# A change to a kernel

A Trainium2 kernel in raw Bass. Each change is traced through the code before it is run; then its result is given, and at the end why.

## The inputs

The reference program's inputs, by name, type and shape:

~~~text
x: float32 [50000, 128]
src: int32 [25000]
dst: int32 [25000]
edge_attr3_4x1: float32 [25000, 4, 1]
edge_attr_70: float32 [25000, 70]
L0_gnn_Wf: float32 [449, 128]
L0_gnn_bf: float32 [128]
L0_gnn_Wq: float32 [128, 128]
L0_gnn_Wk: float32 [128, 128]
L0_gnn_Wa: float32 [128, 1]
L0_gnn_Wu: float32 [128, 128]
L0_gnn_bu: float32 [128]
~~~

## The kernel

This version passes the check below. Parts that the changes do not touch are left out, as marked.

~~~python
from contextlib import ExitStack
import concourse.bass as bass
from concourse import mybir
F32 = mybir.dt.float32
F16 = mybir.dt.float16
I32 = mybir.dt.int32
ALU = mybir.AluOpType
ACT = mybir.ActivationFunctionType
N = 50000
E = 25000
D = 128
H = 4
HF = D // H
EF = 65
Q = 4
ST = Q * 128
NS = -(-E // ST)
NT = NS * Q
NP = NT * 128
HALF = NT // 2
TAIL = E - (NT - 1) * 128
ZP, ZR = 96, 11
ROWS = NS * ZP * ZR
ZK = 7
NZ = NS // ZK
assert NZ * ZK == NS
assert ROWS >= N + ST
AW = D + 4
XW = D + 1
EPS = 1e-5
C = 392
M = 128 * C
XROW = M
ZROW = M + 128
UR = ZROW + 8
B = 8
NB = C // B
CH = C // 2
SN = 512
SHIFT = 15
BIAS = 256
EP, EC = 125, 200
PAD_CODE = (N + BIAS) << SHIFT
PAD = 2.0 ** ((PAD_CODE >> 23) - 127) * (1 + (PAD_CODE & 0x7FFFFF) / 2.0 ** 23)
HI = 98
HG = 4
NHG = 2 * EC // HG
HR = 8
CODES = 25
R = 6
NCH = (N // 128) // R
NMAIN = NCH * R * 128
NREST = N - NMAIN
FLIPS = {k: 2 if k == 9 else 1 for k in range(1, 17)}
EARLY = [(k, j) for k in range(1, 10) for j in range(k - 1, -1, -1)]
PER_STEP = 9
TURN0 = len(EARLY) // PER_STEP
TURNS = 14
HIST0 = TURN0 + TURNS - 1
GROUPS = 4
HISTN = NHG // GROUPS
NSUM = 10
AHEAD = 9
def sort_before(k):
    return 1 + sum(FLIPS[i] + 2 * i + (2 if i >= 10 else 0) for i in range(1, k))
def sort_at(k):
    return k * (k - 1) // 2 % 2
# ... lines 68 to 73 left out
def build(nc, x, src, dst, e_in, ea_in, Wf, bf, Wq, Wk, Wa, Wu, bu, out):
    key_rows = nc.dram_tensor("key_rows", (NP,), I32).ap()
    agg = nc.dram_tensor("agg", (ROWS, AW), F32).ap()
    x1 = nc.dram_tensor("x1", (N, XW), F32).ap()
    edge_d = nc.dram_tensor("edge_d", (E, 8), F32).ap()
    sorted_d = nc.dram_tensor("sorted_d", (128 * SN,), F32).ap()
    row_of = nc.dram_tensor("row_of", (HI * 512,), I32).ap()
    u = [nc.dram_tensor(f"u{i}", (UR, D), F32).ap() for i in range(3)]
    total = [nc.dram_tensor(f"total{i}", (UR, D), F32).ap() for i in range(3)]
    with ExitStack() as ctx:
        def sb(name, shape, dt=F32, stage=None):
            return (stage or ctx).enter_context(nc.sbuf_tensor(name, shape, dt))
        def sem(name):
            return ctx.enter_context(nc.semaphore(name))
        psum = ctx.enter_context(nc.psum_tensor("psum", [128, 4096], F32))
# ... lines 89 to 92 left out
        after = sb("after", [128, 128])
# ... lines 94 to 99 left out
        before = sb("before", [128, Q, ST])
# ... lines 101 to 105 left out
        cont = sb("cont", [128, C])
        in_first = sb("in_first", [128, C])
        is_end = sb("is_end", [128, C])
        first_idx = sb("first_idx", [128, 1], I32)
        chain = sb("chain", [128, 128])
# ... lines 111 to 117 left out
        held = ctx.enter_context(ExitStack())
# ... lines 119 to 136 left out
        sign_lo = [sb(f"sign_lo{i}", [EP, HG, 512], F16, held) for i in range(HR)]
        four = [t[0:HI, :, :].rearrange("p g l -> p (g l)") for t in sign_lo]
        span_f, span_q, span_r = (four[i].bitcast(F32).rearrange("p (t l) -> p t l", t=2) for i in range(3))
        span_i = four[3].bitcast(I32).rearrange("p (t l) -> p t l", t=2)
        balance, cnt, cum = (four[4 + i][:, 0:1024].bitcast(F32) for i in range(3))
        row_i = four[7][:, 0:1024].bitcast(I32)
        base_sb = sb("base_sb", [HI, 1], F32, held)
# ... lines 144 to 176 left out
        hi_set, lo_set, counted, cnt_set, base_done, row_set, row_out = (sem(n) for n in (
            "hi_set", "lo_set", "counted", "cnt_set", "base_done", "row_set", "row_out"))
# ... lines 179 to 192 left out
        DECODE = HIST0 + 5
        PREFIX = HIST0 + 1 + HISTN
        with nc.Block() as block:
# ... lines 196 to 440 left out
            def _(v):
# ... lines 442 to 568 left out
                def spans():
                    v.wait_ge(base_done, 1)
                    v.tensor_copy(base_sb[:, :], side[0:HI, 0:1]).then_inc(cnt_set, 1)
                    v.wait_ge(cnt_set, 5)
                    v.tensor_scalar(span_f[:, 0, :], cum[:, :], base_sb[:, 0:1], -1.0, ALU.add, ALU.add
                                    ).then_inc(cnt_set, 1)
                    v.wait_ge(cnt_set, 6)
                    v.scalar_tensor_tensor(span_f[:, 1, :], span_f[:, 0, :], 1.0, cnt[:, :], ALU.add, ALU.subtract
                                           ).then_inc(cnt_set, 1)
                    v.wait_ge(cnt_set, 7)
                    v.tensor_scalar(span_i[:, :, :], span_f[:, :, :], 1.0 / C, None, ALU.mult).then_inc(cnt_set, 1)
                    v.wait_ge(cnt_set, 8)
                    v.tensor_copy(span_q[:, :, :], span_i[:, :, :]).then_inc(cnt_set, 1)
                    v.wait_ge(cnt_set, 9)
                    v.scalar_tensor_tensor(span_r[:, :, :], span_q[:, :, :], -float(C), span_f[:, :, :], ALU.mult, ALU.add
                                           ).then_inc(cnt_set, 1)
                    v.wait_ge(cnt_set, 10)
                    v.scalar_tensor_tensor(span_q[:, :, :], span_r[:, :, :], float(C), span_q[:, :, :], ALU.is_ge, ALU.add
                                           ).then_inc(cnt_set, 1)
                    v.tensor_scalar(span_r[:, :, :], span_r[:, :, :], 0.0, None, ALU.is_lt).then_inc(cnt_set, 1)
                    v.wait_ge(cnt_set, 12)
                    v.tensor_tensor(span_q[:, :, :], span_q[:, :, :], span_r[:, :, :], ALU.subtract).then_inc(cnt_set, 1)
                def rows_of_nodes():
                    v.wait_ge(cnt_set, 13)
                    v.tensor_tensor(span_r[:, 0, :], span_q[:, 0, :], span_q[:, 1, :], ALU.not_equal).then_inc(cnt_set, 1)
                    v.scalar_tensor_tensor(span_r[:, 1, :], span_q[:, 0, :], float(XROW), span_f[:, 0, :],
                                           ALU.add, ALU.subtract).then_inc(cnt_set, 1)
                    v.wait_ge(cnt_set, 15)
                    v.tensor_tensor(span_r[:, 1, :], span_r[:, 1, :], span_r[:, 0, :], ALU.mult).then_inc(cnt_set, 1)
                    v.wait_ge(cnt_set, 16)
                    v.tensor_tensor(span_f[:, 0, :], span_f[:, 0, :], span_r[:, 1, :], ALU.add).then_inc(cnt_set, 1)
                    v.tensor_scalar(span_r[:, 0, :], cnt[:, :], 0.0, None, ALU.is_equal).then_inc(cnt_set, 1)
                    v.wait_ge(cnt_set, 18)
                    v.tensor_scalar(span_r[:, 1, :], span_f[:, 0, :], -1.0, float(ZROW), ALU.mult, ALU.add
                                    ).then_inc(cnt_set, 1)
                    v.wait_ge(cnt_set, 19)
                    v.tensor_tensor(span_r[:, 1, :], span_r[:, 1, :], span_r[:, 0, :], ALU.mult).then_inc(cnt_set, 1)
                    v.wait_ge(cnt_set, 20)
                    v.tensor_tensor(row_i[:, :], span_f[:, 0, :], span_r[:, 1, :], ALU.add).then_inc(row_set, 1)
# ... lines 608 to 627 left out
                def chains():
                    v.wait_ge(key0_done, 1)
                    v.scalar_tensor_tensor(chain[:, :], side[:, 128:256], keyf[:, C - 1:C], after[:, :],
                                           ALU.is_equal, ALU.mult).then_inc(dec_set, 1)
                for s in range(NS):
# ... lines 633 to 653 left out
                    if s == PREFIX + 1:
                        chains()
                        spans()
                    if s == PREFIX + 2:
# ... lines 658 to 696 left out
        far_row = sb("far_row", [128, C], I32)
        wt = psum[:, 1024:1024 + C * H].rearrange("p (c h) -> p c h", h=H)
        inv_even = psum[:, 1024 + C * H:1024 + C * H + C * H // 2].rearrange("p (c h) -> p c h", h=H)
        inv_odd = sb("inv_odd", [128, C // 2, H])
        carry = bank[1][:, 0:D]
        inv_first = sb("inv_first", [128, H])
        cross_sum = sb("cross_sum", [128, D])
        held = ctx.enter_context(ExitStack())
# ... lines 705 to 710 left out
        xc = [sb(f"xc{i}", [128, R * XW], F32, held) for i in range(4)]
        ag = [sb(f"ag{i}", [128, R, AW], F32, held) for i in range(4)]
# ... lines 713 to 715 left out
        res = [sb(f"res{i}", [128, R, D], F32, held) for i in range(4)]
        normed = [sb(f"normed{i}", [128, R, XW], F32, held) for i in range(2)]
        stats = sb("stats", [128, R, 6], F32, held)
        mv = [sb(f"mv{i}", [128, R, 2], F32, held) for i in range(4)]
        log_v = [sb(f"log_v{i}", [128, R], F32, held) for i in range(2)]
        rstd = [sb(f"rstd{i}", [128, R], F32, held) for i in range(4)]
        shift = [sb(f"shift{i}", [128, R], F32, held) for i in range(4)]
        def shape(s):
            return (NREST, 1) if s == NCH else (128, R)
# ... lines 725 to 729 left out
        def norm_sems(tag):
            return (*(sem(tag + n) for n in ("res_set", "stat_set", "mv_set", "log_set", "rstd_set", "shift_set",
                                             "normed_set")), [sem(f"{tag}written{i}") for i in range(2)])
        def moments(v, s, sems):
            P, RR = shape(s)
# ... lines 735 to 743 left out
        def root(act, s, sems):
            P, RR = shape(s)
# ... lines 746 to 751 left out
        def shifts(v, s, sems):
            P, RR = shape(s)
            res_set, stat_set, mv_set, log_set, rstd_set, shift_set, normed_set, written = sems
            v.wait_ge(rstd_set, s + 1)
            v.scalar_tensor_tensor(shift[s % 4][0:P, 0:RR], mv[s % 4][0:P, 0:RR, 0], -1.0, rstd[s % 4][0:P, 0:RR],
                                   ALU.mult, ALU.mult).then_inc(shift_set, 1)
        def scale(act, s, sems, rows=None):
            P, RR = shape(s)
# ... lines 760 to 771 left out
        def put(sp, s, sems, to, w=D):
            P, RR = shape(s)
# ... lines 774 to 782 left out
        far_set, far_i_set = sem("n_far_set"), sem("n_far_i_set")
# ... lines 784 to 788 left out
        def node_sync(sp):
            for s in range(NCH + 1):
                P, RR = shape(s)
                if s >= 4:
                    sp.wait_ge(n_res, s - 3)
                sp.dma_start(xcv(s % 4, P, RR, D), chunk(x, s, D)).then_inc(chunk_in[s % 4], 16)
                sp.dma_start(ag[s % 4][0:P, 0:RR, :], chunk(agg, s, AW)).then_inc(chunk_in[s % 4], 16)
                if s >= 4:
                    put(sp, s - 4, n_sems, x1, XW)
            for s in range(NCH - 3, NCH + 1):
                put(sp, s, n_sems, x1, XW)
        def node_gpsimd(g):
            for c in range(C):
                g.indirect_dma_start(edge_s[:, c, :], None, edge_d[:, :], bass.IndirectOffsetOnAxis(
                    ap=edge_id[:, c:c + 1], axis=0)).then_inc(edge_in[c // CH], 16)
            for i in range(2):
                g.wait_ge(n_written[i], (NCH + 2 - i) // 2 * 16)
        def node_scalar(act):
            act.preload_act_table_set("natural_log_exp_and_others")
            for s in range(NCH + 4):
                if s <= NCH:
                    P, RR = shape(s)
                    act.wait_ge(chunk_in[s % 4], s // 4 * 32 + 32)
                    act.activation(decay[0:P, s % 4, 0:RR], ag[s % 4][0:P, 0:RR, D], ACT.Exp, scale=-1.0
                                   ).then_inc(decay_set, 1)
                if 2 <= s <= NCH + 2:
                    root(act, s - 2, n_sems)
                if s >= 3:
                    scale(act, s - 3, n_sems, fin_idx)
                if s <= NCH:
                    act.wait_ge(xa_turned, s + 1)
                    if s >= 1:
                        act.wait_ge(node_mm, s)
                    b = 4 * (s % 2)
                    for h in range(halves(s)):
                        c = min(RR - 4 * h, 4) * 128
                        act.copy(xa_t[:, h * 512:h * 512 + c], bank[b + h][:, 0:c]).then_inc(xa_t_set, 1)
        def node_tensor(pe):
            for s in range(NCH + 1):
                P, RR = shape(s)
                b = 4 * (s % 2)
                pe.wait_ge(xa_set, s + 1)
                for r in range(RR):
                    t = pe.transpose(bank[b + r // 4][:, r % 4 * 128:r % 4 * 128 + P], xa[0:P, r, :],
                                     ident[0:P, 0:P])
                t.then_inc(xa_turned, 1)
                if s >= 2:
                    pe.wait_ge(n_res, s - 1)
                for h in range(halves(s)):
                    c = min(RR - 4 * h, 4)
                    pe.matmul(bank[b + 2 + h][0:P, 0:c * 128], first_row[:, 0:P],
                              bu4[:, 0:c, :].rearrange("p r f -> p (r f)"), start=True, stop=False)
                pe.wait_ge(xa_t_set, s * 2 + halves(s))
                for r in range(RR):
                    o = bank[b + 2 + r // 4][0:P, r % 4 * 128:r % 4 * 128 + 128]
                    t = pe.matmul(o, xa_t[:, r * 128:r * 128 + P], wu[:, :], start=False,
                                  stop=(r % 4 == 3 or r == RR - 1))
                t.then_inc(node_mm, 1)
            pe.wait_ge(wt_set, 9)
            pe.matmul(bank[0][:, 0:H], chain[:, :], e_last[:, :], start=True, stop=True).then_inc(last_done, 1)
        def node_vector(v):
            def make_xa(s):
                P, RR = shape(s)
# ... lines 852 to 859 left out
            def make_res(s):
                P, RR = shape(s)
# ... lines 862 to 916 left out
        gx = [sb(f"gx{i}", [128, B * XW], F32, held) for i in range(4)]
        z_even = [sb(f"z_even{i}", [128, B // 2, D], F32, held) for i in range(2)]
        z_odd = [bank[i].rearrange("p (j f) -> p j f", f=D) for i in range(2)]
        shared = bank[7].rearrange("p (j f) -> p j f", f=D)
        last_z = sb("last_z", [128, D], F32, held)
        us = [sb(f"us{i}", [128, B, D], F32, held) for i in range(3)]
        tp = [sb(f"tp{i}", [128, B, D], F32, held) for i in range(3)]
        tn = [sb(f"tn{i}", [128, B, D], F32, held) for i in range(3)]
        first_u = sb("first_u", [128, D], F32, held)
        cross = sb("cross", [128, D], F32, held)
        g_in = [sem(f"h_g_in{i}") for i in range(4)]
        t_in = [sem(f"h_t_in{i}") for i in range(3)]
        u_out = [sem(f"h_u_out{i}") for i in range(3)]
        t_out = [sem(f"h_t_out{i}") for i in range(3)]
        (z_set, run_set, us_set, shared_set, tn_set, row_kept, first_in, last_kept, carried, x_set, x_out) = (
            sem("h_" + n) for n in ("z_set", "run_set", "us_set", "shared_set", "tn_set", "row_kept", "first_in",
                                    "last_kept", "carried", "x_set", "x_out"))
        def hop(h):
# ... lines 935 to 941 left out
            run0, x0 = h * C, h * 3
            t0 = (h - 1) * NB
            def slot(b, m, n):
                return n * ((NB - 1 - b % m) // m + 1) + b // m
            def rows(t, b):
                return t[0:M, :].rearrange("(p c) f -> p c f", c=C)[:, b * B:(b + 1) * B, :]
            def outs(i, n):
                return slot(i, 3, n + 1) * 16
            def by_head(t):
                return t.rearrange("p j (h f) -> p j h f", h=H)
            def per_head(w):
                return w.unsqueeze(3).to_broadcast([128, B // 2, H, HF])
            def half(t, i):
                return t.rearrange("p (j t) f -> p j t f", t=2)[:, :, i, :]
            def gxv(i):
                return gx[i][:, 0:B * width].rearrange("p (j f) -> p j f", j=B)
            with nc.Block() as block:
                @block.sync
                def _(sp):
                    if h == 0:
                        node_sync(sp)
                    for b in range(NB + 1):
                        if h and b < NB:
                            if b >= 3:
                                sp.wait_ge(tn_set, (t0 + b - 2) * 2)
                            sp.dma_start(tp[b % 3][:, :, :], rows(so_far, b)).then_inc(t_in[b % 3], 16)
                        if b >= 1:
                            k = b - 1
                            if h < 3:
                                sp.wait_ge(us_set, (done + k + 1) * 2)
                                sp.dma_start(rows(u[h], k), us[k % 3][:, :, :]).then_inc(u_out[k % 3], 16)
                            if h:
                                sp.wait_ge(tn_set, (t0 + k + 1) * 2)
                                sp.dma_start(rows(target, k), tn[k % 3][:, :, :]).then_inc(t_out[k % 3], 16)
                    sp.wait_ge(x_set, x0 + 3)
                    if h < 3:
                        sp.dma_start(u[h][XROW:XROW + 128, :], cross[:, :]).then_inc(x_out, 16)
                        for i in range(3):
                            sp.wait_ge(u_out[i], outs(i, h))
                    else:
                        sp.dma_start(target[XROW:XROW + 128, :], cross[:, :]).then_inc(x_out, 16)
                    if h:
                        for i in range(3):
                            sp.wait_ge(t_out[i], outs(i, h - 1))
                    sp.wait_ge(x_out, h * 16 + 16)
                @block.gpsimd
                def _(g):
                    if h == 0:
                        node_gpsimd(g)
                    for b in range(NB):
                        if b >= 4:
                            g.wait_ge(z_set, (done + b - 3) * 2)
                            if h == 0:
                                g.wait_ge(row_kept, b - 3)
                        for j in range(B):
                            c = b * B + j
                            if h == 0 and c % CH == 0:
                                g.wait_ge(far_i_set, c // CH + 1)
                            g.indirect_dma_start(gx[b % 4][:, j * width:(j + 1) * width], None, source[:, :],
                                                 bass.IndirectOffsetOnAxis(ap=idx[:, c:c + 1], axis=0)
                                                 ).then_inc(g_in[b % 4], 16)
                    for i in range(3):
                        if h < 3:
                            g.wait_ge(u_out[i], outs(i, h))
                        else:
                            g.wait_ge(t_out[i], outs(i, 2))
                    table = u[h] if h < 3 else target
                    g.indirect_dma_start(first_u[:, :], None, table[0:M, :],
                                         bass.IndirectOffsetOnAxis(ap=first_idx[:, 0:1], axis=0)
                                         ).then_inc(first_in, 16)
                    g.wait_ge(first_in, h * 16 + 16)
                @block.tensor
                def _(pe):
                    if h == 0:
                        node_tensor(pe)
                    pe.wait_ge(last_kept, h + 1)
                    pe.matmul(carry, chain[:, :], last_z[:, :], start=True, stop=True).then_inc(carried, 1)
                @block.scalar
                def _(act):
                    if h == 0:
                        node_scalar(act)
                    if h:
                        for b in range(NB):
                            for i in range(2):
                                n = (done + b) * 2 + i
                                act.wait_ge(us_set, n + 1)
                                if b or i:
                                    act.wait_ge(tn_set, (t0 + b) * 2 + i)
                                act.mul(shared, half(us[b % 3][:, :, :], i), share).then_inc(shared_set, 1)
                    else:
                        for b in range(NB):
                            act.wait_ge(g_in[b % 4], (slot(b, 4, h) + 1) * B * 16)
                            act.copy(far_row[:, b * B:(b + 1) * B], gxv(b % 4)[:, :, D].bitcast(I32)
                                     ).then_inc(row_kept, 1)
                @block.vector
                def _(v):
                    if h == 0:
                        node_vector(v)
                    def add_total(b, i):
                        if i == 0:
                            v.wait_ge(t_in[b % 3], slot(b, 3, h - 1) * 16 + 16)
                            if b >= 3:
                                v.wait_ge(t_out[b % 3], slot(b, 3, h - 1) * 16)
                        v.wait_ge(shared_set, (t0 + b) * 2 + i + 1)
                        v.tensor_tensor(half(tn[b % 3][:, :, :], i), shared, half(tp[b % 3][:, :, :], i), ALU.add
                                        ).then_inc(tn_set, 1)
                    for b in range(NB):
                        z = (z_even[b % 2][:, :, :], z_odd[b % 2])
                        was = z_odd[1 - b % 2]
                        v.wait_ge(g_in[b % 4], (slot(b, 4, h) + 1) * B * 16)
                        w = wt[:, b * B:(b + 1) * B, :]
                        for i in range(2):
                            v.tensor_tensor(by_head(z[i]), by_head(half(gxv(b % 4)[:, :, 0:D], i)),
                                            per_head(half(w, i)), ALU.mult).then_inc(z_set, 1)
                        if h and b >= 1:
                            add_total(b - 1, 0)
                        v.wait_ge(z_set, (done + b + 1) * 2)
                        for j in range(B):
                            c = b * B + j
                            if c == 0:
                                continue
                            prev = z[(j - 1) % 2][:, (j - 1) // 2, :] if j else was[:, B // 2 - 1, :]
                            here = z[j % 2][:, j // 2, :]
                            if c >= 2:
                                v.wait_ge(run_set, run0 + c - 1)
                            v.scalar_tensor_tensor(here, prev, cont[:, c:c + 1], here, ALU.mult, ALU.add
                                                   ).then_inc(run_set, 1)
                            if h and b >= 1 and j == 3:
                                add_total(b - 1, 1)
                        v.wait_ge(run_set, run0 + b * B + B - 1)
                        if b == NB - 1:
                            v.tensor_copy(last_z[:, :], z[1][:, B // 2 - 1, :]).then_inc(last_kept, 1)
                        if h < 3 and b >= 3:
                            v.wait_ge(u_out[b % 3], slot(b, 3, h) * 16)
                        if h and b >= 3:
                            v.wait_ge(shared_set, (t0 + b - 2) * 2)
                        cs = slice(b * B // 2, (b + 1) * B // 2)
                        for i, r in enumerate((inv_even[:, cs, :], inv_odd[:, cs, :])):
                            v.tensor_tensor(by_head(half(us[b % 3][:, :, :], i)), by_head(z[i]), per_head(r), ALU.mult
                                            ).then_inc(us_set, 1)
                    if h:
                        add_total(NB - 1, 0)
                        add_total(NB - 1, 1)
                    v.wait_ge(carried, h + 1)
                    v.tensor_tensor(cross[:, :].rearrange("p (h f) -> p h f", h=H),
                                    carry.rearrange("p (h f) -> p h f", h=H),
                                    inv_first[:, :].unsqueeze(2).to_broadcast([128, H, HF]), ALU.mult
                                    ).then_inc(x_set, 1)
                    v.wait_ge(x_set, x0 + 1)
                    v.scalar_tensor_tensor(cross_sum[:, :], cross[:, :], share, cross_sum[:, :], ALU.mult, ALU.add
                                           ).then_inc(run_set, 1)
                    v.wait_ge(first_in, h * 16 + 16)
                    v.wait_ge(run_set, run0 + C)
                    if h < 3:
                        v.tensor_tensor(cross[:, :], cross[:, :], first_u[:, :], ALU.add).then_inc(x_set, 2)
                    else:
                        v.tensor_tensor(cross[:, :], cross_sum[:, :], first_u[:, :], ALU.add).then_inc(x_set, 2)
        for h in range(4):
            hop(h)
        held.close()
        xc = [sb(f"o_xc{i}", [128, R * XW], F32, held) for i in range(4)]
        ag = [sb(f"o_ag{i}", [128, R, AW], F32, held) for i in range(4)]
        res = [sb(f"o_res{i}", [128, R, D], F32, held) for i in range(4)]
        normed = [sb(f"o_normed{i}", [128, R, D], F32, held) for i in range(2)]
        stats = sb("o_stats", [128, R, 6], F32, held)
        mv = [sb(f"o_mv{i}", [128, R, 2], F32, held) for i in range(4)]
        log_v = [sb(f"o_log_v{i}", [128, R], F32, held) for i in range(2)]
        rstd = [sb(f"o_rstd{i}", [128, R], F32, held) for i in range(4)]
        shift = [sb(f"o_shift{i}", [128, R], F32, held) for i in range(4)]
# ... lines 1111 to 1113 left out
        o_res, o_normed, o_written = o_sems[0], o_sems[6], o_sems[7]
        with nc.Block() as block:
            @block.sync
            def _(sp):
                for s in range(NCH + 1):
                    P, RR = shape(s)
                    if s >= 4:
                        sp.wait_ge(o_res, s - 3)
                    sp.dma_start(xcv(s % 4, P, RR, XW), chunk(x1, s, XW)).then_inc(o_in[s % 4], 16)
                    if s >= 4:
                        put(sp, s - 4, o_sems, out)
                for s in range(NCH - 3, NCH + 1):
                    put(sp, s, o_sems, out)
                for i in range(2):
                    sp.wait_ge(o_written[i], (NCH + 2 - i) // 2 * 16)
            @block.gpsimd
            def _(g):
                for s in range(NCH + 1):
                    P, RR = shape(s)
                    if s >= 4:
                        g.wait_ge(o_res, s - 3)
                    for r in range(RR):
                        at = fin_rest[:, :] if s == NCH else fin_idx[:, s * R + r:s * R + r + 1]
                        g.indirect_dma_start(ag[s % 4][0:P, r, 0:D], None, total[2][:, :],
                                             bass.IndirectOffsetOnAxis(ap=at, axis=0)).then_inc(o_row[s % 4], 16)
            @block.scalar
            def _(act):
                for s in range(NCH + 2):
                    if s <= NCH:
                        root(act, s, o_sems)
                    if s >= 1:
                        scale(act, s - 1, o_sems)
            @block.vector
            def _(v):
                for s in range(NCH + 2):
                    if s <= NCH:
                        P, RR = shape(s)
                        v.wait_ge(o_in[s % 4], s // 4 * 16 + 16)
                        v.wait_ge(o_row[s % 4], (s // 4 * R + RR) * 16)
                        if s >= 4:
                            v.wait_ge(o_normed, s - 3)
                        v.scalar_tensor_tensor(res[s % 4][0:P, 0:RR, :], xcv(s % 4, P, RR, XW)[:, :, 0:D], 2.0,
                                               ag[s % 4][0:P, 0:RR, 0:D], ALU.mult, ALU.add).then_inc(o_res, 1)
                        moments(v, s, o_sems)
                    if s >= 1:
                        shifts(v, s - 1, o_sems)
_INS = ['x', 'src', 'dst', 'edge_attr3_4x1', 'edge_attr_70', 'L0_gnn_Wf', 'L0_gnn_bf', 'L0_gnn_Wq', 'L0_gnn_Wk',
        'L0_gnn_Wa', 'L0_gnn_Wu', 'L0_gnn_bu']
def kernel(**inputs):
# ... lines 1163 to 1168 left out
    for name in _INS:
        a = _np.ascontiguousarray(inputs[name])
        arrays[f"in_{name}_dram"] = a
        args.append(nc.dram_tensor(f"in_{name}_dram", a.shape, _mybir.dt.from_np(a.dtype), kind="ExternalInput").ap())
    args.append(nc.dram_tensor("out_0_dram", (N, D), _mybir.dt.float32, kind="ExternalOutput").ap())
# ... lines 1174 to 1177 left out
~~~

## The check

Each version is built for the chip and then run in the instruction-level simulator with its race detector on. The run must end, and the outputs must be finite and agree with the reference within bounds. A version can fail by a data race, a semaphore race, a deadlock, NaN or inf, wrong values, a read of memory that it has not written, or a refusal by the build. The simulator fills memory that was never written with NaN and refuses most reads of bytes that still belong to an earlier tile.

## Change 1, to the kernel above

~~~diff
--- before.py
+++ after.py
@@ -30,8 +30,7 @@
 EPS = 1e-5
 C = 392
 M = 128 * C
-XROW = M
-ZROW = M + 128
+ZROW = M
 UR = ZROW + 8
 B = 8
 NB = C // B
@@ -135,11 +134,9 @@
         lo_up = sb("lo_up", [EP, 2 * EC], F32, held)
         hot_hi = [sb(f"hot_hi{i}", [EP, HG, HI], F16, held) for i in range(HR)]
         sign_lo = [sb(f"sign_lo{i}", [EP, HG, 512], F16, held) for i in range(HR)]
-        four = [t[0:HI, :, :].rearrange("p g l -> p (g l)") for t in sign_lo]
-        span_f, span_q, span_r = (four[i].bitcast(F32).rearrange("p (t l) -> p t l", t=2) for i in range(3))
-        span_i = four[3].bitcast(I32).rearrange("p (t l) -> p t l", t=2)
-        balance, cnt, cum = (four[4 + i][:, 0:1024].bitcast(F32) for i in range(3))
-        row_i = four[7][:, 0:1024].bitcast(I32)
+        four = [t[0:HI, :, :].rearrange("p g l -> p (g l)")[:, 0:1024] for t in sign_lo]
+        balance, cnt, cum, end_row, empty, to_zero = (four[i].bitcast(F32) for i in range(6))
+        row_i = four[6].bitcast(I32)
         base_sb = sb("base_sb", [HI, 1], F32, held)
         code = sb("code", [128, C], I32, held)
         first_n = sb("first_n", [128, 1], F32, held)
@@ -566,45 +563,20 @@
                     v.wait_ge(cnt_set, 2)
                     v.tensor_copy(cnt[:, 0:1], cum[:, 0:1]).then_inc(cnt_set, 1)
                     v.tensor_tensor(cnt[:, 1:512], cum[:, 1:512], cum[:, 0:511], ALU.subtract).then_inc(cnt_set, 1)
-                def spans():
+                def rows_of_nodes():
                     v.wait_ge(base_done, 1)
                     v.tensor_copy(base_sb[:, :], side[0:HI, 0:1]).then_inc(cnt_set, 1)
                     v.wait_ge(cnt_set, 5)
-                    v.tensor_scalar(span_f[:, 0, :], cum[:, :], base_sb[:, 0:1], -1.0, ALU.add, ALU.add
+                    v.tensor_scalar(end_row[:, :], cum[:, :], base_sb[:, 0:1], -1.0, ALU.add, ALU.add
                                     ).then_inc(cnt_set, 1)
-                    v.wait_ge(cnt_set, 6)
-                    v.scalar_tensor_tensor(span_f[:, 1, :], span_f[:, 0, :], 1.0, cnt[:, :], ALU.add, ALU.subtract
-                                           ).then_inc(cnt_set, 1)
+                    v.tensor_scalar(empty[:, :], cnt[:, :], 0.0, None, ALU.is_equal).then_inc(cnt_set, 1)
                     v.wait_ge(cnt_set, 7)
-                    v.tensor_scalar(span_i[:, :, :], span_f[:, :, :], 1.0 / C, None, ALU.mult).then_inc(cnt_set, 1)
+                    v.tensor_scalar(to_zero[:, :], end_row[:, :], -1.0, float(ZROW), ALU.mult, ALU.add
+                                    ).then_inc(cnt_set, 1)
                     v.wait_ge(cnt_set, 8)
-                    v.tensor_copy(span_q[:, :, :], span_i[:, :, :]).then_inc(cnt_set, 1)
+                    v.tensor_tensor(to_zero[:, :], to_zero[:, :], empty[:, :], ALU.mult).then_inc(cnt_set, 1)
                     v.wait_ge(cnt_set, 9)
-                    v.scalar_tensor_tensor(span_r[:, :, :], span_q[:, :, :], -float(C), span_f[:, :, :], ALU.mult, ALU.add
-                                           ).then_inc(cnt_set, 1)
-                    v.wait_ge(cnt_set, 10)
-                    v.scalar_tensor_tensor(span_q[:, :, :], span_r[:, :, :], float(C), span_q[:, :, :], ALU.is_ge, ALU.add
-                                           ).then_inc(cnt_set, 1)
-                    v.tensor_scalar(span_r[:, :, :], span_r[:, :, :], 0.0, None, ALU.is_lt).then_inc(cnt_set, 1)
-                    v.wait_ge(cnt_set, 12)
-                    v.tensor_tensor(span_q[:, :, :], span_q[:, :, :], span_r[:, :, :], ALU.subtract).then_inc(cnt_set, 1)
-                def rows_of_nodes():
-                    v.wait_ge(cnt_set, 13)
-                    v.tensor_tensor(span_r[:, 0, :], span_q[:, 0, :], span_q[:, 1, :], ALU.not_equal).then_inc(cnt_set, 1)
-                    v.scalar_tensor_tensor(span_r[:, 1, :], span_q[:, 0, :], float(XROW), span_f[:, 0, :],
-                                           ALU.add, ALU.subtract).then_inc(cnt_set, 1)
-                    v.wait_ge(cnt_set, 15)
-                    v.tensor_tensor(span_r[:, 1, :], span_r[:, 1, :], span_r[:, 0, :], ALU.mult).then_inc(cnt_set, 1)
-                    v.wait_ge(cnt_set, 16)
-                    v.tensor_tensor(span_f[:, 0, :], span_f[:, 0, :], span_r[:, 1, :], ALU.add).then_inc(cnt_set, 1)
-                    v.tensor_scalar(span_r[:, 0, :], cnt[:, :], 0.0, None, ALU.is_equal).then_inc(cnt_set, 1)
-                    v.wait_ge(cnt_set, 18)
-                    v.tensor_scalar(span_r[:, 1, :], span_f[:, 0, :], -1.0, float(ZROW), ALU.mult, ALU.add
-                                    ).then_inc(cnt_set, 1)
-                    v.wait_ge(cnt_set, 19)
-                    v.tensor_tensor(span_r[:, 1, :], span_r[:, 1, :], span_r[:, 0, :], ALU.mult).then_inc(cnt_set, 1)
-                    v.wait_ge(cnt_set, 20)
-                    v.tensor_tensor(row_i[:, :], span_f[:, 0, :], span_r[:, 1, :], ALU.add).then_inc(row_set, 1)
+                    v.tensor_tensor(row_i[:, :], end_row[:, :], to_zero[:, :], ALU.add).then_inc(row_set, 1)
                 def decode():
                     v.wait_ge(code_in, 16)
                     v.tensor_scalar(edge_id[:, :], code[:, :], (1 << SHIFT) - 1, None, ALU.bitwise_and
@@ -653,8 +625,6 @@
                         take_counts()
                     if s == PREFIX + 1:
                         chains()
-                        spans()
-                    if s == PREFIX + 2:
                         rows_of_nodes()
                     v.wait_ge(mm_done, s + 1)
                     v.tensor_scalar(neg[:, :], b_h[:, :], 0.0, None, ALU.min).then_inc(neg_set, 1)
@@ -922,14 +892,13 @@
         us = [sb(f"us{i}", [128, B, D], F32, held) for i in range(3)]
         tp = [sb(f"tp{i}", [128, B, D], F32, held) for i in range(3)]
         tn = [sb(f"tn{i}", [128, B, D], F32, held) for i in range(3)]
-        first_u = sb("first_u", [128, D], F32, held)
         cross = sb("cross", [128, D], F32, held)
         g_in = [sem(f"h_g_in{i}") for i in range(4)]
         t_in = [sem(f"h_t_in{i}") for i in range(3)]
         u_out = [sem(f"h_u_out{i}") for i in range(3)]
         t_out = [sem(f"h_t_out{i}") for i in range(3)]
-        (z_set, run_set, us_set, shared_set, tn_set, row_kept, first_in, last_kept, carried, x_set, x_out) = (
-            sem("h_" + n) for n in ("z_set", "run_set", "us_set", "shared_set", "tn_set", "row_kept", "first_in",
+        (z_set, run_set, us_set, shared_set, tn_set, row_kept, last_kept, carried, x_set, x_out) = (
+            sem("h_" + n) for n in ("z_set", "run_set", "us_set", "shared_set", "tn_set", "row_kept",
                                     "last_kept", "carried", "x_set", "x_out"))
         def hop(h):
             source = x1 if h == 0 else u[h - 1]
@@ -939,7 +908,7 @@
             so_far = (None, u[0], total[0], total[1])[h]
             target = total[h - 1] if h else None
             done = h * NB
-            run0, x0 = h * C, h * 3
+            run0 = h * (C - 1)
             t0 = (h - 1) * NB
             def slot(b, m, n):
                 return n * ((NB - 1 - b % m) // m + 1) + b // m
@@ -955,159 +924,124 @@
                 return t.rearrange("p (j t) f -> p j t f", t=2)[:, :, i, :]
             def gxv(i):
                 return gx[i][:, 0:B * width].rearrange("p (j f) -> p j f", j=B)
-            with nc.Block() as block:
-                @block.sync
-                def _(sp):
-                    if h == 0:
-                        node_sync(sp)
-                    for b in range(NB + 1):
-                        if h and b < NB:
-                            if b >= 3:
-                                sp.wait_ge(tn_set, (t0 + b - 2) * 2)
-                            sp.dma_start(tp[b % 3][:, :, :], rows(so_far, b)).then_inc(t_in[b % 3], 16)
-                        if b >= 1:
-                            k = b - 1
-                            if h < 3:
-                                sp.wait_ge(us_set, (done + k + 1) * 2)
-                                sp.dma_start(rows(u[h], k), us[k % 3][:, :, :]).then_inc(u_out[k % 3], 16)
-                            if h:
-                                sp.wait_ge(tn_set, (t0 + k + 1) * 2)
-                                sp.dma_start(rows(target, k), tn[k % 3][:, :, :]).then_inc(t_out[k % 3], 16)
-                    sp.wait_ge(x_set, x0 + 3)
+            def hop_sync(sp):
+                if h == 1:
+                    sp.wait_ge(x_out, 16)
+                elif h:
+                    for i in range(3):
+                        sp.wait_ge(t_out[i], outs(i, h - 2))
+                for b in range(NB + 1):
+                    if h and b < NB:
+                        if h > 1 or b >= 3:
+                            sp.wait_ge(tn_set, (t0 + b - 2) * 2)
+                        sp.dma_start(tp[b % 3][:, :, :], rows(so_far, b)).then_inc(t_in[b % 3], 16)
+                    if b >= 1:
+                        k = b - 1
+                        if h < 3:
+                            sp.wait_ge(us_set, (done + k + 1) * 2)
+                            sp.dma_start(rows(u[h], k), us[k % 3][:, :, :]).then_inc(u_out[k % 3], 16)
+                        if h:
+                            sp.wait_ge(tn_set, (t0 + k + 1) * 2)
+                            sp.dma_start(rows(target, k), tn[k % 3][:, :, :]).then_inc(t_out[k % 3], 16)
+            def hop_gpsimd(g):
+                if h == 1:
+                    g.wait_ge(row_kept, NB)
+                for b in range(NB):
+                    if b >= 4:
+                        g.wait_ge(z_set, (done + b - 3) * 2)
+                        if h == 0:
+                            g.wait_ge(row_kept, b - 3)
+                    for j in range(B):
+                        c = b * B + j
+                        if h == 0 and c % CH == 0:
+                            g.wait_ge(far_i_set, c // CH + 1)
+                        g.indirect_dma_start(gx[b % 4][:, j * width:(j + 1) * width], None, source[:, :],
+                                             bass.IndirectOffsetOnAxis(ap=idx[:, c:c + 1], axis=0)
+                                             ).then_inc(g_in[b % 4], 16)
+                for i in range(3):
                     if h < 3:
-                        sp.dma_start(u[h][XROW:XROW + 128, :], cross[:, :]).then_inc(x_out, 16)
-                        for i in range(3):
-                            sp.wait_ge(u_out[i], outs(i, h))
+                        g.wait_ge(u_out[i], outs(i, h))
                     else:
-                        sp.dma_start(target[XROW:XROW + 128, :], cross[:, :]).then_inc(x_out, 16)
-                    if h:
-                        for i in range(3):
-                            sp.wait_ge(t_out[i], outs(i, h - 1))
-                    sp.wait_ge(x_out, h * 16 + 16)
-                @block.gpsimd
-                def _(g):
-                    if h == 0:
-                        node_gpsimd(g)
+                        g.wait_ge(t_out[i], outs(i, 2))
+                table = u[h] if h < 3 else target
+                g.wait_ge(x_set, 2 * h + 1)
+                g.indirect_dma_start(table[0:M, :], bass.IndirectOffsetOnAxis(ap=first_idx[:, 0:1], axis=0),
+                                     (cross if h < 3 else cross_sum)[:, :], None, compute_op=ALU.add).then_inc(x_out, 16)
+                g.wait_ge(x_out, h * 16 + 16)
+            def hop_tensor(pe):
+                pe.wait_ge(last_kept, h + 1)
+                pe.matmul(carry, chain[:, :], last_z[:, :], start=True, stop=True).then_inc(carried, 1)
+            def hop_scalar(act):
+                if h:
                     for b in range(NB):
-                        if b >= 4:
-                            g.wait_ge(z_set, (done + b - 3) * 2)
-                            if h == 0:
-                                g.wait_ge(row_kept, b - 3)
-                        for j in range(B):
-                            c = b * B + j
-                            if h == 0 and c % CH == 0:
-                                g.wait_ge(far_i_set, c // CH + 1)
-                            g.indirect_dma_start(gx[b % 4][:, j * width:(j + 1) * width], None, source[:, :],
-                                                 bass.IndirectOffsetOnAxis(ap=idx[:, c:c + 1], axis=0)
-                                                 ).then_inc(g_in[b % 4], 16)
-                    for i in range(3):
-                        if h < 3:
-                            g.wait_ge(u_out[i], outs(i, h))
-                        else:
-                            g.wait_ge(t_out[i], outs(i, 2))
-                    table = u[h] if h < 3 else target
-                    g.indirect_dma_start(first_u[:, :], None, table[0:M, :],
-                                         bass.IndirectOffsetOnAxis(ap=first_idx[:, 0:1], axis=0)
-                                         ).then_inc(first_in, 16)
-                    g.wait_ge(first_in, h * 16 + 16)
-                @block.tensor
-                def _(pe):
-                    if h == 0:
-                        node_tensor(pe)
-                    pe.wait_ge(last_kept, h + 1)
-                    pe.matmul(carry, chain[:, :], last_z[:, :], start=True, stop=True).then_inc(carried, 1)
-                @block.scalar
-                def _(act):
-                    if h == 0:
-                        node_scalar(act)
-                    if h:
-                        for b in range(NB):
-                            for i in range(2):
-                                n = (done + b) * 2 + i
-                                act.wait_ge(us_set, n + 1)
-                                if b or i:
-                                    act.wait_ge(tn_set, (t0 + b) * 2 + i)
-                                act.mul(shared, half(us[b % 3][:, :, :], i), share).then_inc(shared_set, 1)
-                    else:
-                        for b in range(NB):
-                            act.wait_ge(g_in[b % 4], (slot(b, 4, h) + 1) * B * 16)
-                            act.copy(far_row[:, b * B:(b + 1) * B], gxv(b % 4)[:, :, D].bitcast(I32)
-                                     ).then_inc(row_kept, 1)
-                @block.vector
-                def _(v):
-                    if h == 0:
-                        node_vector(v)
-                    def add_total(b, i):
-                        if i == 0:
-                            v.wait_ge(t_in[b % 3], slot(b, 3, h - 1) * 16 + 16)
-                            if b >= 3:
-                                v.wait_ge(t_out[b % 3], slot(b, 3, h - 1) * 16)
-                        v.wait_ge(shared_set, (t0 + b) * 2 + i + 1)
-                        v.tensor_tensor(half(tn[b % 3][:, :, :], i), shared, half(tp[b % 3][:, :, :], i), ALU.add
-                                        ).then_inc(tn_set, 1)
+                        for i in range(2):
+                            n = (done + b) * 2 + i
+                            act.wait_ge(us_set, n + 1)
+                            if b or i:
+                                act.wait_ge(tn_set, (t0 + b) * 2 + i)
+                            act.mul(shared, half(us[b % 3][:, :, :], i), share).then_inc(shared_set, 1)
+                else:
                     for b in range(NB):
-                        z = (z_even[b % 2][:, :, :], z_odd[b % 2])
-                        was = z_odd[1 - b % 2]
-                        v.wait_ge(g_in[b % 4], (slot(b, 4, h) + 1) * B * 16)
-                        w = wt[:, b * B:(b + 1) * B, :]
-                        for i in range(2):
-                            v.tensor_tensor(by_head(z[i]), by_head(half(gxv(b % 4)[:, :, 0:D], i)),
-                                            per_head(half(w, i)), ALU.mult).then_inc(z_set, 1)
-                        if h and b >= 1:
-                            add_total(b - 1, 0)
-                        v.wait_ge(z_set, (done + b + 1) * 2)
-                        for j in range(B):
-                            c = b * B + j
-                            if c == 0:
-                                continue
-                            prev = z[(j - 1) % 2][:, (j - 1) // 2, :] if j else was[:, B // 2 - 1, :]
-                            here = z[j % 2][:, j // 2, :]
-                            if c >= 2:
-                                v.wait_ge(run_set, run0 + c - 1)
-                            v.scalar_tensor_tensor(here, prev, cont[:, c:c + 1], here, ALU.mult, ALU.add
-                                                   ).then_inc(run_set, 1)
-                            if h and b >= 1 and j == 3:
-                                add_total(b - 1, 1)
-                        v.wait_ge(run_set, run0 + b * B + B - 1)
-                        if b == NB - 1:
-                            v.tensor_copy(last_z[:, :], z[1][:, B // 2 - 1, :]).then_inc(last_kept, 1)
-                        if h < 3 and b >= 3:
-                            v.wait_ge(u_out[b % 3], slot(b, 3, h) * 16)
-                        if h and b >= 3:
-                            v.wait_ge(shared_set, (t0 + b - 2) * 2)
-                        cs = slice(b * B // 2, (b + 1) * B // 2)
-                        for i, r in enumerate((inv_even[:, cs, :], inv_odd[:, cs, :])):
-                            v.tensor_tensor(by_head(half(us[b % 3][:, :, :], i)), by_head(z[i]), per_head(r), ALU.mult
-                                            ).then_inc(us_set, 1)
-                    if h:
-                        add_total(NB - 1, 0)
-                        add_total(NB - 1, 1)
-                    v.wait_ge(carried, h + 1)
-                    v.tensor_tensor(cross[:, :].rearrange("p (h f) -> p h f", h=H),
-                                    carry.rearrange("p (h f) -> p h f", h=H),
-                                    inv_first[:, :].unsqueeze(2).to_broadcast([128, H, HF]), ALU.mult
-                                    ).then_inc(x_set, 1)
-                    v.wait_ge(x_set, x0 + 1)
+                        act.wait_ge(g_in[b % 4], (slot(b, 4, h) + 1) * B * 16)
+                        act.copy(far_row[:, b * B:(b + 1) * B], gxv(b % 4)[:, :, D].bitcast(I32)
+                                 ).then_inc(row_kept, 1)
+            def hop_vector(v):
+                def add_total(b, i):
+                    if i == 0:
+                        v.wait_ge(t_in[b % 3], slot(b, 3, h - 1) * 16 + 16)
+                        if h > 1 or b >= 3:
+                            v.wait_ge(t_out[b % 3], slot(b, 3, h - 1) * 16)
+                    v.wait_ge(shared_set, (t0 + b) * 2 + i + 1)
+                    v.tensor_tensor(half(tn[b % 3][:, :, :], i), shared, half(tp[b % 3][:, :, :], i), ALU.add
+                                    ).then_inc(tn_set, 1)
+                for b in range(NB):
+                    z = (z_even[b % 2][:, :, :], z_odd[b % 2])
+                    was = z_odd[1 - b % 2]
+                    v.wait_ge(g_in[b % 4], (slot(b, 4, h) + 1) * B * 16)
+                    w = wt[:, b * B:(b + 1) * B, :]
+                    for i in range(2):
+                        v.tensor_tensor(by_head(z[i]), by_head(half(gxv(b % 4)[:, :, 0:D], i)),
+                                        per_head(half(w, i)), ALU.mult).then_inc(z_set, 1)
+                    if h and b >= 1:
+                        add_total(b - 1, 0)
+                    v.wait_ge(z_set, (done + b + 1) * 2)
+                    for j in range(B):
+                        c = b * B + j
+                        if c == 0:
+                            continue
+                        prev = z[(j - 1) % 2][:, (j - 1) // 2, :] if j else was[:, B // 2 - 1, :]
+                        here = z[j % 2][:, j // 2, :]
+                        if c >= 2:
+                            v.wait_ge(run_set, run0 + c - 1)
+                        v.scalar_tensor_tensor(here, prev, cont[:, c:c + 1], here, ALU.mult, ALU.add
+                                               ).then_inc(run_set, 1)
+                        if h and b >= 1 and j == 3:
+                            add_total(b - 1, 1)
+                    v.wait_ge(run_set, run0 + b * B + B - 1)
+                    if b == NB - 1:
+                        v.tensor_copy(last_z[:, :], z[1][:, B // 2 - 1, :]).then_inc(last_kept, 1)
+                    if h < 3 and b >= 3:
+                        v.wait_ge(u_out[b % 3], slot(b, 3, h) * 16)
+                    if h and b >= 3:
+                        v.wait_ge(shared_set, (t0 + b - 2) * 2)
+                    cs = slice(b * B // 2, (b + 1) * B // 2)
+                    for i, r in enumerate((inv_even[:, cs, :], inv_odd[:, cs, :])):
+                        v.tensor_tensor(by_head(half(us[b % 3][:, :, :], i)), by_head(z[i]), per_head(r), ALU.mult
+                                        ).then_inc(us_set, 1)
+                if h:
+                    add_total(NB - 1, 0)
+                    add_total(NB - 1, 1)
+                v.wait_ge(carried, h + 1)
+                v.tensor_tensor(cross[:, :].rearrange("p (h f) -> p h f", h=H),
+                                carry.rearrange("p (h f) -> p h f", h=H),
+                                inv_first[:, :].unsqueeze(2).to_broadcast([128, H, HF]), ALU.mult
+                                ).then_inc(x_set, 1)
+                if h:
+                    v.wait_ge(x_set, 2 * h)
                     v.scalar_tensor_tensor(cross_sum[:, :], cross[:, :], share, cross_sum[:, :], ALU.mult, ALU.add
-                                           ).then_inc(run_set, 1)
-                    v.wait_ge(first_in, h * 16 + 16)
-                    v.wait_ge(run_set, run0 + C)
-                    if h < 3:
-                        v.tensor_tensor(cross[:, :], cross[:, :], first_u[:, :], ALU.add).then_inc(x_set, 2)
-                    else:
-                        v.tensor_tensor(cross[:, :], cross_sum[:, :], first_u[:, :], ALU.add).then_inc(x_set, 2)
-        for h in range(4):
-            hop(h)
-        held.close()
-        xc = [sb(f"o_xc{i}", [128, R * XW], F32, held) for i in range(4)]
-        ag = [sb(f"o_ag{i}", [128, R, AW], F32, held) for i in range(4)]
-        res = [sb(f"o_res{i}", [128, R, D], F32, held) for i in range(4)]
-        normed = [sb(f"o_normed{i}", [128, R, D], F32, held) for i in range(2)]
-        stats = sb("o_stats", [128, R, 6], F32, held)
-        mv = [sb(f"o_mv{i}", [128, R, 2], F32, held) for i in range(4)]
-        log_v = [sb(f"o_log_v{i}", [128, R], F32, held) for i in range(2)]
-        rstd = [sb(f"o_rstd{i}", [128, R], F32, held) for i in range(4)]
-        shift = [sb(f"o_shift{i}", [128, R], F32, held) for i in range(4)]
+                                           ).then_inc(x_set, 1)
+            return hop_sync, hop_gpsimd, hop_tensor, hop_scalar, hop_vector
+        hops = [hop(h) for h in range(4)]
         o_in = [sem(f"o_in{i}") for i in range(4)]
         o_row = [sem(f"o_row{i}") for i in range(4)]
         o_sems = norm_sems("o_")
@@ -1115,6 +1049,9 @@
         with nc.Block() as block:
             @block.sync
             def _(sp):
+                node_sync(sp)
+                for hop_of in hops:
+                    hop_of[0](sp)
                 for s in range(NCH + 1):
                     P, RR = shape(s)
                     if s >= 4:
@@ -1128,6 +1065,9 @@
                     sp.wait_ge(o_written[i], (NCH + 2 - i) // 2 * 16)
             @block.gpsimd
             def _(g):
+                node_gpsimd(g)
+                for hop_of in hops:
+                    hop_of[1](g)
                 for s in range(NCH + 1):
                     P, RR = shape(s)
                     if s >= 4:
@@ -1138,6 +1078,9 @@
                                              bass.IndirectOffsetOnAxis(ap=at, axis=0)).then_inc(o_row[s % 4], 16)
             @block.scalar
             def _(act):
+                node_scalar(act)
+                for hop_of in hops:
+                    hop_of[3](act)
                 for s in range(NCH + 2):
                     if s <= NCH:
                         root(act, s, o_sems)
@@ -1145,6 +1088,9 @@
                         scale(act, s - 1, o_sems)
             @block.vector
             def _(v):
+                node_vector(v)
+                for hop_of in hops:
+                    hop_of[4](v)
                 for s in range(NCH + 2):
                     if s <= NCH:
                         P, RR = shape(s)
@@ -1157,6 +1103,11 @@
                         moments(v, s, o_sems)
                     if s >= 1:
                         shifts(v, s - 1, o_sems)
+            @block.tensor
+            def _(pe):
+                node_tensor(pe)
+                for hop_of in hops:
+                    hop_of[2](pe)
 _INS = ['x', 'src', 'dst', 'edge_attr3_4x1', 'edge_attr_70', 'L0_gnn_Wf', 'L0_gnn_bf', 'L0_gnn_Wq', 'L0_gnn_Wk',
         'L0_gnn_Wa', 'L0_gnn_Wu', 'L0_gnn_bu']
 def kernel(**inputs):
~~~

### Trace

1. Hunks in order.
- Constants: `XROW` goes, `ZROW = M`, so `UR = M + 8`.
- `four` views are cut to 1024 F16 columns; `end_row`, `empty`, `to_zero`, `row_i` are [98, 512].
- `spans` is merged into `rows_of_nodes`; `cnt_set` now counts 5 to 9; it is called at `PREFIX + 1`.
- `first_u` and `first_in` go; `run0 = h * (C - 1)`; `x0` goes.
- The four hop `nc.Block()`s become functions. The gather into `first_u` becomes a scatter-add of `cross` or `cross_sum` into `table[0:M, :]`. Waits on `x_set`, `x_out`, `t_out`, `tn_set`, `row_kept` change.
- `held.close()` and the `o_*` tiles go; the output stage reuses `xc`, `ag`, `res`, `normed`, `stats`, `mv`, `log_v`, `rstd`, `shift`.
- Node stage, four hops and output stage share one block, so the block boundaries between them disappear.

2. `rows_of_nodes`. `take_counts` leaves `cnt_set` at 4. The `base_sb` copy gives 5, `end_row` 6, `empty` 7; `to_zero` waits 7 and gives 8; the multiply waits 8 and gives 9; `row_i` waits 9. Every read follows its writer. `row_i = end_row + (ZROW - end_row) * empty` sends empty nodes to row 50176, inside `UR`. The code that zeroes the `ZROW` rows is left out.

3. Counts. NB = 392 / 8 = 49. `run_set` gets 391 increments per hop now that the `cross_sum` update counts on `x_set`, so `run0 = 391h` fits; the last wait is `run0 + 391`. `x_set`: hop 0 gives 1, hop 1 gives 2 and 3, hop 2 gives 4 and 5, hop 3 gives 6 and 7. VectorE waits `2h` (the `cross` write) and GpSimd waits `2h + 1` (1, 3, 5, 7). All are reachable. `outs(0, 0)` = 17 × 16, for b = 0, 3, ..., 48; slots 1 and 2 have 16 trips each. No deadlock appears here.

4. `cross` and `carry` across hops. The scatter of hop h reads `cross`; GpSimd waits `x_out >= 16h + 16` before the hop h+1 gathers, and VectorE waits on `g_in` for those gathers before it rewrites `cross`. The `carry` matmul of hop h+1 waits `last_kept`, raised by VectorE after those same gathers, which follow `x_set`. Both reuses close through that chain.

5. `gx` across hops. Gathers b = 0..3 of hop h+1 have no `z_set` wait, but they follow `x_set >= 2h + 1`, raised at the end of VectorE's hop h. ScalarE's reads of `gx` in hop 0 are covered by the new `g.wait_ge(row_kept, NB)`, which also covers `far_row`.

6. `us` across hops. At b < 3 VectorE skips `u_out`, yet GpSimd waited `u_out[i] >= outs(i, h)` before the next gathers, so the stores are done. ScalarE's reads of `us` precede `shared_set`, which `add_total` waited on through b = 48. Closed by `g_in` and `shared_set`.

7. `tp`, `tn`, `total`. For h = 2, b = 0 the sync engine waits `t_out[i] >= outs(i, 0)`, so `total[0]` is stored and every `add_total` of hop 1 that read `tp` has finished. For h = 1 it waits `x_out >= 16` before reading `u[0]`, so the scatter-add has landed. `tn[b % 3]` waits `t_out >= slot(b, 3, h - 1) * 16`, which at h = 2, b = 0 is 17 × 16. These hold.

8. `shared` (bank 7). At b = 0, i = 0 of hop 2 ScalarE skips `tn_set` and waits only `us_set >= 98 * 2 + 1`. That increment follows hop 2's gathers, which follow `x_set >= 3`. `x_set` was raised by later VectorE instructions, after the last `add_total` in that engine's FIFO. The old read of bank 7 is finished.

9. Values. For h = 0, `cross` enters `u[0]`, which seeds the total as `so_far`; skipping the `cross_sum` update at h = 0 fits that. For h = 1, 2 the `tn` sums come from `us`, without `cross`, and `cross_sum` supplies it at h = 3. Can `first_idx` repeat an index? The Trainium skill, DMA: Bandwidth & Descriptors, says repeated destination indices in one scatter keep only one addend. The writer of `first_idx` and the initial value of `cross_sum` are left out, so this stays open.

10. Output stage, `xc`. The sync engine runs `hop_sync` for h = 3, then:
`sp.dma_start(xcv(s % 4, P, RR, XW), chunk(x1, s, XW))` for s = 0..3 with no wait. Its last wait was `tn_set`, raised by VectorE long after the node stage read `xc`. `x1` was written before `n_written`, which GpSimd waited on ahead of the gathers that led to `tn_set`. Ordered.

11. Output stage, `ag` and `total[2]`. GpSimd waits `t_out[i] >= outs(i, 2)` and `x_out >= 64` before gathering `total[2]`. The node loads into `ag` and ScalarE's `decay` reads precede `n_written`. No conflict.

12. Output stage, `normed`, `mv`, `rstd`, `shift`, `log_v`, `stats`. VectorE starts after `o_row`, downstream of `n_written`, so the node-stage stores from `normed` are done before `scale` writes it. But `normed` is now [128, R, XW] where `o_normed` was [128, R, D]. Does `put(sp, s, o_sems, out)` with `w=D` slice 128 of 129 columns? `put` and `scale` are left out; the parameter `w` suggests a slice, and the printed lines show no mismatch.

13. Node stage against hop 0 shared a block before, so nothing changes there. `held` is no longer closed, and tiles are only removed, so space shrinks.

14. Semaphore waits met by different increments. `u_out[k % 3]` at the hop border: hop h+1's first store follows `us_set`, after GpSimd saw the full count. `t_out[0]`: hop 2's first store follows `tn_set` and the sync engine's own full wait. `g_in[b % 4]` in hop h+1: all hop h gathers were awaited by VectorE before `x_set`. ScalarE's hop 0 waits on `g_in` finish before `row_kept >= 49`. `t_in[0]` at hop 2 follows the `t_out` wait. `x_out`: the sync engine waits 16; the next increment is the hop 1 scatter, behind `u_out` stores that the sync engine issues after that wait. Ordered. The wait `tn_set >= (t0 + b - 2) * 2` is 94 at h = 2, b = 0, already passed.

15. `us[b % 3]` in hop 3 at b < 3: the stores of hop 2 were awaited by GpSimd. At b >= 3 only ScalarE reads it, under `shared_set`. `last_z` is rewritten after `carried` was awaited. Same-engine: the `cross_sum` update of hop 2 reads hop 1's write, linked through `x_set >= 3` and `g_in`.

16. The scatter of hop 1 adds into `u[1]` after `u_out`; no other DMA touches `u[1]` then, since `so_far` for h = 2 is `total[0]`. Accumulate is legal from GpSimd, with an SBUF source.

17. Weighing. No printed reuse is left unordered by the removal of the blocks. The riskiest new access is the scatter-add through `first_idx`, ordered by the `u_out`/`t_out`, `x_set` and `x_out` waits. Repeated indices there, or the wider `normed`, rest on unseen lines. The version is forecast to pass, with wrong values or a race as the residual risks.

Verdict before the run: it passes the check (chance of passing: 57 in 100).

### Result

The version passed the check.

## Why change 1 passed

A near version failed with a data race:

~~~text
RaceCondition: Single-core race (core 0)
WRITE(gx0) without proper synchronization with prior op READ(gx0) which is Activation instruction #1638, but this WRITE is only synchronized with Activation instructions through #1634. The current op is SDMA packets on SWDGE queue 0 (qPoolDynamic) engines 0,1,2,3,4,5,6,7,8,9,10,11,12,13,14,15 (#1374 on engine 0).
Prior Instruction I-19611 : ACT TensorCopy wait:S[h_g_in0]>=1664 out=[dt.int32@far_row_set+384:[[392, 128], [1, 8]]] in=[dt.int32@gx0_set+128:[[1032, 128], [129, 8]]]  update:S[h_row_kept]++1
[cut]
~~~

From that version to this one:

~~~diff
--- before.py
+++ after.py
@@ -909,5 +909,5 @@
             target = total[h - 1] if h else None
             done = h * NB
-            run0 = h * C
+            run0 = h * (C - 1)
             t0 = (h - 1) * NB
             def slot(b, m, n):
@@ -945,4 +945,6 @@
                             sp.dma_start(rows(target, k), tn[k % 3][:, :, :]).then_inc(t_out[k % 3], 16)
             def hop_gpsimd(g):
+                if h == 1:
+                    g.wait_ge(row_kept, NB)
                 for b in range(NB):
                     if b >= 4:
~~~

The weakest place is `gx` at the border of hop 0 and hop 1. In hop 0 ScalarE also reads `gx`, through `act.copy(far_row[...], gxv(b % 4)[:, :, D]...)`. The hop 1 gathers for b < 4 skip the `if b >= 4` waits. In the original kernel the end of hop 0's `nc.Block()` stood between these accesses, and the change removes it.

The message names the read. `far_row_set+384` is b = 48, 48 % 4 = 0 gives `gx0`, and (12 + 1) × 8 × 16 = 1664 is its `g_in0` wait. The write is a GpSimd-queue DMA, a gather of hop 1 at b = 0, the next writes into `gx0` after that read.

Without the new line, GpSimd's last wait on ScalarE is `row_kept >= 45` at b = 48, which leaves copies 45 to 48 uncovered. These four copies match the gap from #1634 to #1638. The printed waits on `u_out`, `x_set` and `x_out` do not pass through these copies.

The rule is that, with no block end between, an overwrite needs a semaphore chain from every other engine that read the buffer. The message enforces it, and the Trainium skill, Trainium Architecture — The Big Picture, says engines synchronize only through semaphores. `g.wait_ge(row_kept, NB)` waits for all 49 copies and closes the chain. The other hunk, `run0 = h * (C - 1)`, does not touch this race: it fits VectorE's `run_set` waits to 391 increments per hop.

The trace in hindsight. Step 5 decided it: it saw that the first gathers of a hop lack a `z_set` wait and named `g.wait_ge(row_kept, NB)` as the cover for ScalarE's reads of `gx`. The counts 391, 17, 16, 197, 94 and 64 recompute.

Steps 2, 9 and 12 left points open on left-out lines: the zero rows, `first_idx`, `cross_sum`, `put` and `scale`. The pass settles the wider `normed` and the values for these inputs in the simulator. It does not settle what the scatter-add would give on a chip (not run).

To carry over. When several blocks are merged into one, list every engine that reads each rotating buffer in the last trips of a stage. Then check that the first writes of the next stage, which often skip the `b >= n` waits, have a semaphore chain from each of those readers.
